# A change to a kernel

A Trainium2 kernel in raw Bass. Each change is traced through the code before it is run; then its result is given, and at the end why.

## The inputs

From the reference program:

~~~python
kernel_name = 'mk_decoder_postln_d1_seqx_r8_68d850'
~~~

The reference program's inputs, by name, type and shape:

~~~text
x: float32 [64, 64, 128]
ctx_768: float32 [64, 64, 96]
L0_attn_g1: float32 [128]
L0_attn_Wq: float32 [1024, 128]
L0_attn_Wkv: float32 [128, 128]
L0_attn_Wout: float32 [128, 1024]
L0_attn_g2: float32 [128]
L0_xattn_Wq: float32 [128, 1024]
L0_xattn_Wk: float32 [96, 1024]
L0_xattn_Wv: float32 [96, 1024]
L0_xattn_Wo: float32 [1024, 128]
L0_xattn_bo: float32 [128]
L0_ffn_Wr: float32 [8, 128]
L0_ffn_br: float32 [8]
L0_ffn_Wl1: float32 [8, 128, 512]
L0_ffn_bl1: float32 [8, 512]
L0_ffn_Wl2: float32 [8, 256, 128]
L0_ffn_bl2: float32 [8, 128]
L0_ffn_biases_N: float32 [8]
~~~

## The kernel

This version passes the check below. Parts that the changes do not touch are left out, as marked.

~~~python
from contextlib import ExitStack
import concourse.bass as bass
from concourse import mybir
F32 = mybir.dt.float32
F32R = mybir.dt.float32r
BF16 = mybir.dt.bfloat16
U32 = mybir.dt.uint32
ALU = mybir.AluOpType
ACT = mybir.ActivationFunctionType
AX = mybir.AxisListType
P = 128
D = 128
SEQ = 64
PB = P // SEQ
HEADS = 16
DH = 64
NBLK = HEADS * DH // P
# ... lines 18 to 20 left out
def later(t, n):
    return t >= n if isinstance(t, int) else True
def decoder(nc, x, ctxT, g1, wqT, wkvT, woutT, g2, xwq, xwk, xwvT, xwo, bo, wrT, br, wl1, bl1, wl2, bl2, bN, out, xbuf, zbuf):
    TOK = x.shape[0]
    T = TOK // P
    CD = ctxT.shape[0]
    NE = wrT.shape[1]
    HID = wl2.shape[2] * P
    NH = HID // P
    GT = 4
    G = T // GT
    GN = GT * P
    W = NBLK * P
# ... lines 34 to 44 stand in the diff
    with ctx:
        def sb(name, shape, dt=F32):
            return ctx.enter_context(nc.sbuf_tensor(name, shape, dt))
        def sem(name):
            return ctx.enter_context(nc.semaphore(name))
        bank = [ctx.enter_context(nc.psum_tensor(f"bank{i}", [P, 512], F32)) for i in range(8)]
        ident = sb("ident", [P, P])
# ... lines 52 to 54 left out
        ones = sb("ones", [P, 1])
# ... lines 56 to 74 left out
        early = sb("early", [P, 2 * W])
        xwvT_sb = early[:, 0:NBLK * CD].rearrange("p (a c) -> p a c", a=NBLK)
        xwo_sb = early[:, W:2 * W].rearrange("p (a d) -> p a d", a=NBLK)
        t_sb = early[:, 0:W].rearrange("p (b h) -> p b h", b=2)
        sg = early[:, W:W + W // 2].rearrange("p (b h) -> p b h", b=2)
        gg = early[:, W + W // 2:2 * W].rearrange("p (b h) -> p b h", b=2)
        vo_hi, vo_lo = sb("vo_hi", [CD, NVO, HW], F32R), sb("vo_lo", [CD, NVO, HW], F32R)
# ... lines 82 to 88 stand in the diff
        ve = sb("ve", [P, 2, 1])
        rs = sb("rs", [P, 2, 1])
        xn = sb("xn", [P, 2, D])
        xs = sb("xs", [P, 2, D])
# ... lines 93 to 101 left out
        QT = sb("QT", [P, 2, NBLK, P])
        KBD = sb("KBD", [P, 2, PB, NBLK, P])
        VBD = sb("VBD", [P, 2, PB, NBLK, P])
        PR = sb("PR", [P, 2, W])
# ... lines 106 to 121 left out
        xg = sb("xg", [P, K2, GT, ROW])
        blank = sb("blank", [P, ROW], U32)
        fT = sb("fT", [P, GT, P])
        iota8 = sb("iota8", [P, NE])
        tri_b, ones_b = sb("tri_b", [P, P], BF16), sb("ones_b", [P, P], BF16)
        topi = sb("topi", [P, GT, 8], U32)
        topf = sb("topf", [P, GT, 8])
        sc = sb("sc", [P, GT, NE])
# ... lines 130 to 137 left out
        before = sb("before", [P, G + 1, NE], BF16)
        where = sb("where", [P, K2, GT, NE])
        slot_f = sb("slot_f", [P, K2, GT])
        slot = sb("slot", [P, 2, K2, GT], U32)
        pex = sb("pex", [P, K2, GT, NE])
# ... lines 143 to 149 stand in the diff
        upto = sb("upto", [P, NE, NE])
        n_tok = sb("n_tok", [P, NE])
# ... lines 152 to 157 left out
        e_tab = sb("e_tab", [P, J], mybir.dt.int32)
        row_tab = sb("row_tab", [P, J], mybir.dt.int32)
        free = KBD[:, :, :, :, :].rearrange("p a b c d -> p (a b c d)")[:, 4096 - 1600:]
        past = free[:, 0:J * (NE - 1)].rearrange("p (j e) -> p j e", j=J)
# ... lines 162 to 179 stand in the diff
        frs = sb("frs", [P, 2, GT])
        fnb = sb("fnb", [P, 2, GT])
        block = ctx.enter_context(nc.Block())
        x_first, x_rest = sem("x_first"), sem("x_rest")
        w_in, w_out, w_vo, w_cross, w_ffn = sem("w_in"), sem("w_out"), sem("w_vo"), sem("w_cross"), sem("w_ffn")
        staged, split, consts = sem("staged"), sem("split"), sem("consts")
# ... lines 186 to 189 left out
        for src, rows, hi, lo in ((xwq, P, xwq_hi, xwq_lo), (xwk, CD, xwk_hi, xwk_lo)):
# ... lines 191 to 198 left out
        a = {n: sem("a_" + n) for n in (
            "stats", "rstd", "xn", "xT_ps", "xT", "xhi", "xlo", "kv", "q", "sq", "vS", "v", "ssq", "pow",
            "cap", "qn", "kn", "knT", "kbd", "qT_ps", "qT", "s", "exp", "sum", "norm", "pT_ps", "pT",
            "o", "oT", "y", "yS", "y1", "yrstd", "yn", "yr", "z1", "zrstd", "x1")}
        b = {n: sem("b_" + n) for n in (
            "vo", "vo_hi", "vo_lo", "zero", "ctx", "chi", "clo", "xs", "xT_ps", "xhi", "xlo", "q", "qT",
            "k", "kbd0", "kbd1", "kbd2", "kbd3", "u", "u0", "u1", "u2", "u3", "s", "max", "sub", "exp", "norm", "sum",
# ... lines 206 to 217 stand in the diff
            with eng.Fori(first // 2, T // 2 - 1) as j:
                body(2 * j, 0)
                body(2 * j + 1, 1)
            for i in range(T - 2, last + 1):
# ... lines 222 to 231 stand in the diff
                return
            fn(t, (q - back) % JB)
        def group_at(i, back):
            return (i - back) // GT if (i - back) % GT == 0 and 0 <= (i - back) // GT < G else None
# ... lines 236 to 267 left out
        def stage_of(fn, i, p, back):
            t = i - back
            if isinstance(t, int) and not 0 <= t < T:
                return
            fn(t, (p - back) % 2)
        @block.sync
        def _(sp):
# ... lines 275 to 288 left out
            sp.dma_start(xbuf.rearrange("(p a) d -> p a d", p=P),
                         blank[:, :].bitcast(F32).unsqueeze(1).broadcast_to([P, xbuf.shape[0] // P, ROW])).then_inc(w_ids, 16)
            sp.wait_ge(a["y"], T)
            sp.dma_start(arena[:, 0:NE * 2 * HID], bl1.partition_broadcast(P)).then_inc(hs["b1"], 16)
            def load_rows(t, q):
                row = nc.sync.value_load(row_tab[0:1, bass.ds(t, 1)], min_val=0, max_val=xbuf.shape[0] - P)
# ... lines 295 to 301 stand in the diff
            for n in range(2):
# ... lines 303 to 321 stand in the diff
            def ln_in(t, p):
                pool.wait_ge(a["stats"], 3 * t + 3)
                nc.gpsimd.tensor_tensor(rs[:, p, :], ve[:, p, :], mhalf[:, 0:1], ALU.pow).then_inc(a["rstd"], 1)
            nc.gpsimd.memset(ident[:, :], 1.0).then_inc(consts, 1)
# ... lines 326 to 333 left out
            nc.gpsimd.affine_select(out=ident[:, :], in_=ident[:, :], compare_op=ALU.is_equal, fill=0.0, base=0,
                                    pattern=[[-1, P]], channel_multiplier=1).then_inc(consts, 1)
# ... lines 336 to 338 left out
            for h in range(PB):
                pool.wait_ge(consts, 8 + h)
                c = causal[h * SEQ:(h + 1) * SEQ, :, :]
                nc.gpsimd.affine_select(out=c, in_=c, compare_op=ALU.is_ge, fill=FUTURE, base=0,
                                        pattern=[[0, HEADS // 2], [-1, SEQ]], channel_multiplier=1)\
                  .then_inc(consts, 1)
            pool.wait_ge(consts, 8 + PB)
            nc.gpsimd.affine_select(out=ident_b[:, :], in_=ident_b[:, :], compare_op=ALU.is_equal, fill=0.0, base=0,
                                    pattern=[[-1, P]], channel_multiplier=1).then_inc(consts, 1)
            pool.wait_ge(consts, 11)
            ln_in(0, 0)
# ... lines 350 to 359 stand in the diff
                           allow_small_or_imprecise_dtypes=True).then_inc(consts, 1)
            nc.gpsimd.iota(tile_no[:, :], pattern=[[1, J]], base=0, channel_multiplier=0,
                           allow_small_or_imprecise_dtypes=True).then_inc(consts, 1)
            nc.gpsimd.iota(tile_row[:, :], pattern=[[P, J]], base=0, channel_multiplier=0,
                           allow_small_or_imprecise_dtypes=True).then_inc(consts, 1)
            nc.gpsimd.dma_start(bo_sb[:, :], bo.partition_broadcast(P)).then_inc(w_cross, 16)
            nc.gpsimd.dma_start(wr_sb[:, :], wrT).then_inc(w_ffn, 16)
# ... lines 367 to 374 stand in the diff
                    pool.wait_ge(a["cap"], t)
# ... lines 376 to 408 left out
            def cross_tail(t, p):
                pool.wait_ge(b["z1"], 3 * t + 3)
                nc.gpsimd.tensor_tensor(rs3[:, :], ve3[:, :], mhalf[:, 0:1], ALU.pow).then_inc(b["zrstd"], 1)
            def cross(i, p):
                if p == 0 and has(i + 2):
# ... lines 414 to 476 stand in the diff
                    nc.gpsimd.tensor_tensor(frs[:, n % 2, :], fve[:, n % 2, :], mhalf[:, 0:GT], ALU.pow)\
                      .then_inc(o["rstd"], 1)
        @block.scalar
        def _(act):
# ... lines 481 to 598 left out
            def cross(i, p):
# ... lines 600 to 603 left out
                if p == 1 and has(i + 1):
# ... lines 605 to 613 stand in the diff
                    stage_of(b_pT, i, p, 2)
# ... lines 615 to 630 left out
                if isinstance(i, int) and i == 0:
                    for c in range(2):
                        p_T(T - 1, 1, c)
                    y_evac(T - 2, 0)
# ... lines 635 to 647 stand in the diff
                if g >= 1:
                    act.wait_ge(f["pex"], g)
# ... lines 650 to 667 left out
            def g_T(t, q):
                act.wait_ge(hs["T2"], t + 1)
                if later(t, 2):
                    act.wait_ge(hs["L2"], t - 1)
# ... lines 672 to 701 stand in the diff
            V.memset(seen[:, :], 0.0)
            V.memset(KBD[:, :, :, 0, :], 0.0)
            V.memset(VBD[:, :, :, 0, :], 0.0).then_inc(zeroed, 1)
            V.memset(KBD[:, :, :, 1:NBLK, :], 0.0).then_inc(b["zero"], 1)
            def split_slice(n):
                _, rows, hi, lo = slices[n]
# ... lines 708 to 793 left out
                V.tensor_scalar(ve3[:, :], mv3[:, 1:2], EPS, None, ALU.add).then_inc(a["z1"], 1)
# ... lines 795 to 867 left out
                V.tensor_scalar(ve3[:, :], mv3[:, 1:2], EPS, None, ALU.add).then_inc(b["z1"], 1)
# ... lines 869 to 873 left out
            def cross(i, p):
                if i == 1:
                    dve.wait_ge(a["pT_ps"], 2 * T)
                    dve.wait_ge(a["norm"], T)
# ... lines 878 to 887 stand in the diff
                stage_of(lambda t, q: b_max(t, q, 1), i, p, 1)
# ... lines 889 to 900 left out
                if i == 0:
                    body(T + 1, 1)
# ... lines 903 to 929 stand in the diff
                V.tensor_reduce(smax[:, :], sc[:, :, :], AX.X, ALU.max).then_inc(f["scored"], 1)
                dve.wait_ge(f["scored"], 2 * g + 2)
                if g >= 1:
                    dve.wait_ge(f["ex"], g)
                V.tensor_tensor(sh[:, :, :], sc[:, :, :], smax[:, :].unsqueeze(2).broadcast_to(shape), ALU.subtract)\
                 .then_inc(f["sh"], 1)
                dve.wait_ge(f["scored"], 2 * g + 1)
                for k in range(GT):
                    V.max(top[:, k, :], scb[:, k, :]).then_inc(f["top"], 1)
            def route_pick(g):
                shape = [P, K2, GT, NE]
                dve_wait(f["top"], GT * (g + 1))
                for k in range(GT):
                    m = V.max_index(topi[:, k, :], top[:, k, :], scb[:, k, :])
                m.then_inc(f["picks"], 1)
                dve.wait_ge(f["picks"], 4 * g + 1)
                V.tensor_copy(topf[:, :, :], topi[:, :, :]).then_inc(f["picks"], 1)
                dve.wait_ge(f["picks"], 4 * g + 2)
                V.tensor_tensor(pick[:, :, :, :], iota8[:, :].unsqueeze(1).unsqueeze(1).broadcast_to(shape),
                                topf[:, :, 0:K2].rearrange("p a k -> p k a").unsqueeze(3).broadcast_to(shape),
                                ALU.is_equal).then_inc(f["picks"], 1)
                dve.wait_ge(f["picks"], 4 * g + 3)
                if g >= 1:
                    dve.wait_ge(f["pos"], g)
                V.tensor_tensor(picked[:, :, :], pick[:, 0, :, :], pick[:, 1, :, :], ALU.add).then_inc(f["picked"], 1)
                dve.wait_ge(f["picked"], g + 1)
                V.tensor_reduce(here[:, :], picked[:, :, :].rearrange("p a e -> p e a"), AX.X, ALU.add)\
                 .then_inc(f["picks"], 1)
                dve.wait_ge(f["picks"], 4 * g + 4)
                V.tensor_tensor(before[:, g + 1, :], before[:, g, :], here[:, :], ALU.add).then_inc(f["before"], 1)
            def route_where(g):
# ... lines 961 to 969 stand in the diff
                V.tensor_reduce(slot_f[:, :, :], where[:, :, :, :], AX.X, ALU.add).then_inc(f["slot_f"], 1)
                dve.wait_ge(f["slot_f"], g + 1)
                V.tensor_copy(slot[:, g % 2, :, :], slot_f[:, :, :]).then_inc(f["slot"], 1)
            def route_gates(g):
                shape = [P, K2, GT, NE]
# ... lines 975 to 977 left out
                dve.wait_ge(f["pex"], g + 1)
                V.tensor_reduce(exk[:, :, :], pex[:, :, :, :], AX.X, ALU.add).then_inc(f["gates"], 1)
                dve.wait_ge(f["gates"], 3 * g + 1)
                V.tensor_tensor(es[:, :], exk[:, 0, :], exk[:, 1, :], ALU.add).then_inc(f["gates"], 1)
# ... lines 982 to 988 stand in the diff
            body(T, 0)
            for i in range(CROSS_END):
# ... lines 991 to 997 stand in the diff
                                steps[:, :].unsqueeze(1).broadcast_to([P, NE, T]), ALU.is_gt).then_inc(f["table"], 1)
                dve.wait_ge(f["table"], 2)
                V.tensor_reduce(n_til[:, :], over[:, :, :], AX.X, ALU.add).then_inc(f["table"], 1)
                dve.wait_ge(f["table"], 3)
# ... lines 1002 to 1004 left out
                V.tensor_reduce(til_end[:, :], til_to[:, :, :], AX.X, ALU.add).then_inc(f["table"], 1)
                dve.wait_ge(f["table"], 5)
                shape = [P, J, NE - 1]
                V.tensor_tensor(past[:, :, :], til_end[:, 0:NE - 1].unsqueeze(1).broadcast_to(shape),
                                tile_no[:, :].unsqueeze(2).broadcast_to(shape), ALU.is_le).then_inc(f["table"], 1)
                dve.wait_ge(f["table"], 6)
                V.tensor_reduce(e_f[:, :], past[:, :, :], AX.X, ALU.add).then_inc(f["table"], 1)
# ... lines 1012 to 1014 left out
                V.tensor_copy(e_tab[:, :], e_f[:, :]).then_inc(f["tab"], 1)
                dve.wait_ge(f["table"], 8)
                V.tensor_reduce(start_f[:, :], pastn[:, :, :], AX.X, ALU.add).then_inc(f["table"], 1)
# ... lines 1018 to 1024 left out
            def x_lo_slot(t, q):
# ... lines 1026 to 1028 left out
                V.tensor_tensor(xT_lo[:, q % 2, :], bank[q % 2][:, 0:P],
                                xT_hi[:, q % 2, :].bitcast(F32), ALU.subtract).then_inc(hs["xlo"], 1)
            def add_b1(t, q):
# ... lines 1032 to 1038 stand in the diff
                dve.wait_ge(hs["silu"], t + 1)
# ... lines 1040 to 1047 stand in the diff
            dve.wait_ge(f["tab"], 2)
            slot_tiles(dve, slot_tile)
# ... lines 1050 to 1068 stand in the diff
                    dve.wait_ge(o["st"], 3 * g + 2)
                    V.tensor_scalar(fve[:, g % 2, :], fmv[:, g % 2, :, 1], EPS, None, ALU.add).then_inc(o["st"], 1)
# ... lines 1071 to 1076 left out
        def _(pe):
            M = nc.tensor.matmul
# ... lines 1079 to 1141 left out
            def values(t, p, s):
# ... lines 1143 to 1247 left out
            def b_y(t, p, bk=1):
# ... lines 1249 to 1253 left out
                for k in range(NBLK):
                    for s in range(PB):
# ... lines 1256 to 1289 stand in the diff
                    M(at[:, tt + 1:GT, :], ones_b[:, :], picked[:, tt:tt + 1, :].broadcast_to([P, GT - 1 - tt, NE]),
                      start=False, stop=False)
                M(at, ones_b[:, :], before[:, g, :].unsqueeze(1).broadcast_to([P, GT, NE]), start=False, stop=True)\
# ... lines 1293 to 1302 stand in the diff
                    bx_T(i + 1, 0)
                    bx_T(i + 2, 1)
# ... lines 1305 to 1310 left out
                    for c in range(4):
                        b_k(i, c)
# ... lines 1313 to 1326 stand in the diff
                if isinstance(i, int) and i == 0:
# ... lines 1328 to 1341 left out
            pe.wait_ge(split, 2 * CROSS_SPLITS)
            pe.wait_ge(b["zero"], 1)
# ... lines 1344 to 1350 stand in the diff
            def layer1(t, q):
# ... lines 1352 to 1358 stand in the diff
            def g_T(t, q):
                pe.wait_ge(hs["g"], t + 1)
                if later(t, 2):
                    pe.wait_ge(hs["gT"], t - 1)
                for c in range(NH):
                    m = nc.tensor.transpose(bank[4 + q % 2][:, c * P:(c + 1) * P], gg[:, q % 2, c * P:(c + 1) * P], ident[:, :])
                m.then_inc(hs["T2"], 1)
# ... lines 1366 to 1380 stand in the diff
            pe.wait_ge(split, 2 * ALL_SPLITS)
            for c in range(NVO):
# ... lines 1383 to 1387 left out
def kernel(x, ctx_768, L0_attn_g1, L0_attn_Wq, L0_attn_Wkv, L0_attn_Wout, L0_attn_g2, L0_xattn_Wq, L0_xattn_Wk,
# ... lines 1389 to 1393 left out
    def lay(v, shape=None, order=None):
# ... lines 1395 to 1400 left out
    B, S, width = x.shape
    NE, _, H2 = L0_ffn_Wl1.shape
    arrays = {
# ... lines 1404 to 1420 left out
        "bl2": lay(L0_ffn_bl2, (-1,)),
        "bN": lay(L0_ffn_biases_N),
    }
    nc = bacc.Bacc("TRN2", target_bir_lowering=False, num_devices=1)
# ... lines 1425 to 1431 stand in the diff
    return r.results[0]["out"].reshape(B, S, width)
~~~

## The check

Each version is built for the chip and then run in the instruction-level simulator with its race detector on. The run must end, and the outputs must be finite and agree with the reference within bounds. A version can fail by a data race, a semaphore race, a deadlock, NaN or inf, wrong values, a read of memory that it has not written, or a refusal by the build. The simulator fills memory that was never written with NaN and refuses most reads of bytes that still belong to an earlier tile.

## Change 1, to the kernel above

~~~diff
--- before.py
+++ after.py
@@ -34,11 +34,12 @@
     HW = W // 2
     CAP = TOK
     K2 = 2
-    J = -(-(K2 * TOK // P + NE - 1) // 4) * 4
+    J = K2 * TOK // P + NE - 1
     JB = 4
     NOWHERE = 1 << 30
-    ROW = D + 1
-    XB = 8
+    ROW = D + 2
+    XB = 12
+    EB = 8
     NVO = HEADS * D // HW
     HVO = HEADS // NVO
     ctx = ExitStack()
@@ -82,7 +83,10 @@
         wr_sb = sb("wr_sb", [P, NE])
         wl1_hi, wl1_lo = sb("wl1_hi", [P, NE, 2 * HID], F32R), sb("wl1_lo", [P, NE, 2 * HID], F32R)
         wl2_sb = sb("wl2_sb", [P, NE, NH, D])
-        b2_sb = sb("b2_sb", [P, NE, D])
+        b2_sb = early[0:3, 0:W]
+        b2_up = early[0:3, W:W + W // 2].bitcast(BF16)
+        b2_part = sb("b2_part", [3, NE, D], BF16)
+        part = sb("part", [3, 3])
         X = sb("X", [P, T, D])
         st = sb("st", [P, 6])
         mv = sb("mv", [P, 2, 2])
@@ -143,7 +147,6 @@
         exk = sb("exk", [P, K2, GT])
         es = sb("es", [P, GT])
         er = sb("er", [P, GT])
-        gate = sb("gate", [P, G, K2, GT])
         eoff = sb("eoff", [P, NE])
         steps = sb("steps", [P, T])
         tile_no, tile_row = sb("tile_no", [P, J]), sb("tile_row", [P, J])
@@ -162,18 +165,14 @@
         pastn = free[:, 504:504 + J * (NE - 1)].rearrange("p (j e) -> p j e", j=J)
         over = free[:, 1008:1008 + NE * T].rearrange("p (e t) -> p e t", e=NE)
         til_to = free[:, 1264:1264 + NE * NE].rearrange("p (a e) -> p a e", a=NE)
-        y_sb = free[:, 1344:1344 + 2 * D].rearrange("p (b d) -> p b d", b=2)
-        xin = KBD[:, :, :, :, :].rearrange("p a b c d -> p (a b c d)")[:, 2 * GT * D:2 * GT * D + XB * ROW]\
+        xin = KBD[:, :, :, :, :].rearrange("p a b c d -> p (a b c d)")[:, 0:XB * ROW]\
             .rearrange("p (b d) -> p b d", b=XB)
         yb = PT[:, JB * D:2 * JB * D].rearrange("p (b d) -> p b d", b=JB)
         gT = stage[:, :].rearrange("p (b h) -> p b h", b=2)
-        zt = VBD[:, :, :, :, :].rearrange("p a b c d -> p (a b c d)")[:, 0:2 * GT * K2 * D]\
-            .rearrange("p (b a k d) -> p b a k d", b=2, a=GT, k=K2)
-        u0 = PR[:, :, :].rearrange("p a w -> p (a w)")[:, 0:2 * GT * D].rearrange("p (b a d) -> p b a d", b=2, a=GT)
-        ux = QT[:, :, :, :].rearrange("p a b c -> p (a b c)")[:, 0:2 * GT * D]\
-            .rearrange("p (b a d) -> p b a d", b=2, a=GT)
-        rr = KBD[:, :, :, :, :].rearrange("p a b c d -> p (a b c d)")[:, 0:2 * GT * D]\
-            .rearrange("p (b a d) -> p b a d", b=2, a=GT)
+        VBD_z = VBD[:, :, :, :, :].rearrange("p a b c d -> p (a b c d)")
+        z_pair = [v.rearrange("p (t k d) -> p t k d", t=2 * GT, k=K2) for v in (
+            VBD_z[:, 0:2 * W], VBD_z[:, 2 * W:4 * W], PR[:, :, :].rearrange("p a w -> p (a w)"),
+            QT[:, :, :, :].rearrange("p a b c -> p (a b c)"))]
         fst = sb("fst", [P, 2, GT, 6])
         fmv = sb("fmv", [P, 2, GT, 2])
         fve = sb("fve", [P, 2, GT])
@@ -206,12 +205,12 @@
             "pT_ps", "pT", "y", "r", "rb", "z1", "zrstd", "x2")}
         f = {n: sem("f_" + n) for n in (
             "xg", "T_ps", "T", "sc_ps", "sc", "scored", "sh", "ex", "top", "picks", "picked", "before", "pos", "where",
-            "slot_f", "slot", "pex", "gates", "gate", "sent0", "sent1", "table", "tab")}
+            "slot_f", "slot", "pex", "gates", "gate", "b2", "sent0", "sent1", "table", "tab")}
         hs = {n: sem("h_" + n) for n in (
             "x0", "x1", "x2", "x3", "T1", "xhi", "xlo", "L1", "t", "silu", "g", "T2", "gT",
             "L2", "y", "yb", "put0", "put1", "put2", "put3", "b1")}
         o = {n: sem("o_" + n) for n in (
-            "z0", "z1", "u0", "ux", "r", "st", "rstd", "nb", "yo", "out")}
+            "z0", "z1", "z2", "z3", "ux", "r", "st", "rstd", "nb", "yo", "out")}
         def pipeline(eng, body, first, last):
             for i in range(first):
                 body(i, i % 2)
@@ -222,10 +221,20 @@
                 body(i, i % 2)
         A_FIRST = 8
         CROSS_END = T + 9
-        CONSTS = 18
+        CONSTS = 19
+        ROUTE_BANK = 5
         def slot_tiles(eng, body):
             for i in range(-2, J + 4):
                 body(i, i % JB)
+        def put_wait(eng, t):
+            eng.wait_ge(hs[f"put{t % JB}"], 16 * (t // JB + 1))
+        def expert_numbers(eng_type, t, known):
+            n = min(EB, J - t)
+            _, values = nc.values_load_multi_w_load_instructions(
+                e_tab[0:1, t:t + n], engines=[eng_type], min_val=0, max_val=NE - 1,
+                skip_runtime_bounds_check_because="an entry counts which of NE - 1 bounds a tile lies past")
+            for k in range(n):
+                known[t + k] = values[k]
         def of_tile(fn, i, q, back):
             t = i - back
             if isinstance(t, int) and not 0 <= t < J:
@@ -295,7 +304,7 @@
                 if later(t, JB):
                     sp.wait_ge(hs["T1"], t - JB + 1)
                 if later(t, XB):
-                    sp.wait_ge(hs[f"put{q}"], 4 * (t - q - JB))
+                    put_wait(sp, t - XB)
                 sp.dma_start(xin[:, t % XB, :], xbuf[bass.ds(row, P), :]).then_inc(hs[f"x{q}"], 16)
             def slot_tile(i, q):
                 of_tile(load_rows, i, q, -2)
@@ -303,19 +312,15 @@
                 sp.wait_ge(f[f"sent{n}"], 16 * GT * K2 * (G // 2))
             sp.wait_ge(f["tab"], 2)
             slot_tiles(sp, slot_tile)
-            z_v = zbuf.rearrange("(t p k) d -> p t k d", p=P, k=K2)
+            z_v = zbuf.rearrange("(p t k) d -> p t k d", p=P, k=K2)
             out_v = out.rearrange("(t p) d -> p t d", p=P)
-            for q in range(JB):
-                sp.wait_ge(hs[f"put{q}"], 16 * (J // JB))
-            for g in range(G + 2):
-                if g < G:
-                    if g >= 2:
-                        sp.wait_ge(o["r"], g - 1)
-                    sp.dma_start(zt[:, g % 2, :, :, :], z_v[:, g * GT:(g + 1) * GT, :, :]).then_inc(o[f"z{g % 2}"], 16)
-                if g >= 2:
-                    n = g - 2
-                    sp.wait_ge(o["yo"], n + 1)
-                    sp.dma_start(out_v[:, n * GT:(n + 1) * GT, :], X[:, n * GT:(n + 1) * GT, :]).then_inc(o["out"], 16)
+            for t in range(J - JB, J):
+                put_wait(sp, t)
+            for n in range(G // 2):
+                sp.dma_start(z_pair[n], z_v[:, 2 * n * GT:2 * (n + 1) * GT, :, :]).then_inc(o[f"z{n}"], 16)
+            for g in range(G):
+                sp.wait_ge(o["yo"], g + 1)
+                sp.dma_start(out_v[:, g * GT:(g + 1) * GT, :], X[:, g * GT:(g + 1) * GT, :]).then_inc(o["out"], 16)
             sp.wait_ge(o["out"], 16 * G)
         @block.gpsimd
         def _(pool):
@@ -350,10 +355,13 @@
             nc.gpsimd.memset(tri_b[:, :], 1.0).then_inc(consts, 1)
             nc.gpsimd.memset(ones_b[:, :], 1.0)
             nc.gpsimd.memset(blank[:, 0:D], 0)
-            nc.gpsimd.memset(blank[:, D:ROW], NOWHERE).then_inc(consts, 1)
+            nc.gpsimd.memset(blank[:, D + 1:ROW], 0)
+            nc.gpsimd.memset(blank[:, D:D + 1], NOWHERE).then_inc(consts, 1)
             pool.wait_ge(consts, 13)
             nc.gpsimd.affine_select(out=tri_b[:, :], in_=tri_b[:, :], compare_op=ALU.is_gt, fill=0.0, base=0,
                                     pattern=[[1, P]], channel_multiplier=-1).then_inc(consts, 1)
+            nc.gpsimd.affine_select(out=part[:, :], in_=ones[0:3, :].broadcast_to([3, 3]), compare_op=ALU.is_equal, fill=0.0,
+                                    base=0, pattern=[[-1, 3]], channel_multiplier=1).then_inc(consts, 1)
             nc.gpsimd.iota(eoff[:, :], pattern=[[CAP, NE]], base=0, channel_multiplier=0,
                            allow_small_or_imprecise_dtypes=True).then_inc(consts, 1)
             nc.gpsimd.iota(steps[:, :], pattern=[[P, T]], base=0, channel_multiplier=0,
@@ -367,8 +375,6 @@
             nc.gpsimd.dma_start(br_sb[:, :], br.partition_broadcast(P)).then_inc(w_ffn, 16)
             nc.gpsimd.dma_start(bN_sb[:, :], bN.partition_broadcast(P)).then_inc(w_ffn, 16)
             nc.gpsimd.dma_start(wl2_sb[:, :, :, :], wl2).then_inc(w_ffn, 16)
-            nc.gpsimd.dma_start(b2_sb[:, :, :].rearrange("p n d -> p (n d)"), bl2.partition_broadcast(P))\
-              .then_inc(w_ffn, 16)
             def norms(t, p):
                 pool.wait_ge(a["ssq"], t + 1)
                 if later(t, 1):
@@ -414,63 +420,56 @@
                     fetch(i + 2, 0)
                     fetch(i + 3, 1)
                 stage_of(cross_tail, i, p, 3)
+                if (g := group_at(i, 11)) is not None:
+                    route_copy(g)
+                for n, part_of in ((12, (0, 1, 2)), (13, (3, 4, 5)), (14, (6, 7))):
+                    if (g := group_at(i, n)) is not None:
+                        for c in part_of:
+                            send(g, c)
                 stage_of(b_weights, i, p, 1)
                 if i == 0:
                     body(T + 1, 1)
                     body(T + 2, 0)
                 if i == 1:
                     body(T + 3, 1)
-                if (g := group_at(i, 11)) is not None:
-                    route_copy(g)
-                if (g := group_at(i, 12)) is not None:
-                    send(g)
             def route_copy(g):
                 pool.wait_ge(b["x2"], GT * (g + 1))
                 if g >= 1:
                     pool.wait_ge(f[f"sent{(g - 1) % 2}"], 16 * GT * K2 * ((g + 1) // 2))
                 if g == 0:
                     pool.wait_ge(w_ids, 16)
-                nc.gpsimd.iota(xg[:, :, :, D:ROW].bitcast(U32), pattern=[[1, K2], [K2 * P, GT], [0, 1]],
-                               base=K2 * P * GT * g, channel_multiplier=K2)
+                nc.gpsimd.iota(xg[:, :, :, D:D + 1].bitcast(U32), pattern=[[1, K2], [K2, GT], [0, 1]],
+                               base=K2 * GT * g, channel_multiplier=K2 * T)
                 for k in range(K2):
                     pool_copy(xg[:, k, :, 0:D], X[:, g * GT:(g + 1) * GT, :]).then_inc(f["xg"], 1)
-            def send(g):
-                pool.wait_ge(f["slot"], g + 1)
-                pool.wait_ge(f["xg"], K2 * (g + 1))
-                for tt in range(GT):
-                    for k in range(K2):
-                        at = bass.IndirectOffsetOnAxis(ap=slot[:, g % 2, k, tt:tt + 1], axis=0)
-                        nc.gpsimd.indirect_dma_start(out=xbuf, out_offset=at, in_=xg[:, k, tt, :], in_offset=None)\
-                          .then_inc(f[f"sent{g % 2}"], 16)
+            def send(g, n):
+                if n == 0:
+                    pool.wait_ge(f["slot"], g + 1)
+                    pool.wait_ge(f["gate"], g + 1)
+                    pool.wait_ge(f["xg"], K2 * (g + 1))
+                tt, k = n // K2, n % K2
+                at = bass.IndirectOffsetOnAxis(ap=slot[:, g % 2, k, tt:tt + 1], axis=0)
+                nc.gpsimd.indirect_dma_start(out=xbuf, out_offset=at, in_=xg[:, k, tt, :], in_offset=None)\
+                  .then_inc(f[f"sent{g % 2}"], 16)
+            pool.wait_ge(b["vo"], NVO)
+            nc.gpsimd.dma_start(b2_sb[:, :], bl2.partition_broadcast(3)).then_inc(w_ffn, 16)
             body(T, 0)
             for i in range(CROSS_END):
                 cross(i, i % 2)
-            def add_b2(t, q):
-                pool.wait_ge(hs["y"], t + 1)
-                if later(t, JB):
-                    pool.wait_ge(hs[f"put{q}"], 4 * (t - q))
-                e = nc.gpsimd.value_load(e_tab[0:1, bass.ds(t, 1)], min_val=0, max_val=NE - 1)
-                nc.gpsimd.tensor_tensor(yb[:, q, :], y_sb[:, q % 2, :],
-                                        b2_sb[:, bass.ds(e, 1), :].rearrange("p n d -> p (n d)"), ALU.add)\
-                  .then_inc(hs["yb"], 1)
             def put(t, q):
                 pool.wait_ge(hs["yb"], t + 1)
-                at = bass.IndirectOffsetOnAxis(ap=xin[:, t % XB, D:ROW].bitcast(U32), axis=0)
+                at = bass.IndirectOffsetOnAxis(ap=xin[:, t % XB, D:D + 1].bitcast(U32), axis=0)
                 nc.gpsimd.indirect_dma_start(out=zbuf, out_offset=at, in_=yb[:, q, :], in_offset=None,
                                              bounds_check=K2 * TOK - 1, oob_is_err=False).then_inc(hs[f"put{q}"], 16)
             def slot_tile(i, q):
-                of_tile(add_b2, i, q, 3)
-                of_tile(put, i, q, 3)
-            pool.wait_ge(f["tab"], 2)
-            pool.wait_ge(w_ffn, 80)
+                of_tile(put, i, q, 2)
             slot_tiles(pool, slot_tile)
             for g in range(G + 1):
                 if g < G:
-                    pool.wait_ge(o["u0"], GT * (g + 1))
-                    if g >= 2:
-                        pool.wait_ge(o["r"], g - 1)
-                    nc.gpsimd.tensor_tensor(ux[:, g % 2, :, :], u0[:, g % 2, :, :], X[:, g * GT:(g + 1) * GT, :], ALU.add)\
-                      .then_inc(o["ux"], 1)
+                    pool.wait_ge(o[f"z{g // 2}"], 16)
+                    here_g = slice(g % 2 * GT, (g % 2 + 1) * GT)
+                    nc.gpsimd.tensor_tensor(X[:, g * GT:(g + 1) * GT, :], X[:, g * GT:(g + 1) * GT, :],
+                                            z_pair[g // 2][:, here_g, 0, :], ALU.add).then_inc(o["ux"], 1)
                 if g >= 1:
                     n = g - 1
                     pool.wait_ge(o["st"], 3 * n + 3)
@@ -605,9 +604,6 @@
                     x_hi(i + 1, 0)
                     x_hi(i + 2, 1)
                 stage_of(lambda t, q: b_exp(t, q, 0), i, p, 1)
-                for c in range(2):
-                    if (g := group_at(i, 7 + c)) is not None:
-                        route_T(g, c)
                 if p == 1 and has(i + 1):
                     load_ctx(i + 1)
                 if p == 1:
@@ -635,13 +631,15 @@
                     for c in range(2):
                         o_T(T - 1, 1, c)
                     y_evac(T - 1, 1)
-                if (g := group_at(i, 10)) is not None:
+                if (g := group_at(i, 7)) is not None:
+                    route_T(g)
+                if (g := group_at(i, 9)) is not None:
                     route_exp(g)
-            def route_T(g, c):
-                act.wait_ge(f["T_ps"], 2 * g + c + 1)
+            def route_T(g):
+                act.wait_ge(f["T_ps"], g + 1)
                 if g >= 1:
-                    act.wait_ge(f["sc_ps"], 2 * (g - 1) + c + 1)
-                nc.scalar.activation(fT[:, 2 * c:2 * c + 2, :].rearrange("d a t -> d (a t)"), bank[1][:, P:3 * P], ACT.Copy)\
+                    act.wait_ge(f["sc_ps"], g)
+                nc.scalar.activation(fT[:, :, :].rearrange("d a t -> d (a t)"), bank[ROUTE_BANK][:, :], ACT.Copy)\
                   .then_inc(f["T"], 1)
             def route_exp(g):
                 act.wait_ge(f["sh"], g + 1)
@@ -672,30 +670,23 @@
                 nc.scalar.activation(gT[:, q % 2, :], bank[4 + q % 2][:, 0:HID], ACT.Copy).then_inc(hs["gT"], 1)
             def y_out(t, q):
                 act.wait_ge(hs["L2"], t + 1)
-                if later(t, 2):
-                    act.wait_ge(hs["yb"], t - 1)
-                nc.scalar.activation(y_sb[:, q % 2, :], bank[6 + q % 2][:, 0:D], ACT.Copy).then_inc(hs["y"], 1)
+                if later(t, JB):
+                    put_wait(act, t - JB)
+                nc.scalar.activation(yb[:, q, :], bank[6 + q % 2][:, 0:D], ACT.Copy, scale=xin[:, t % XB, D + 1:ROW])\
+                  .then_inc(hs["yb"], 1)
             def slot_tile(i, q):
                 of_tile(g_T, i, q, 2)
                 of_tile(y_out, i, q, 2)
                 of_tile(silu, i, q, 0)
                 of_tile(x_hi_slot, i, q, -2)
             slot_tiles(act, slot_tile)
-            for g in range(G + 1):
-                if g < G:
-                    act.wait_ge(o[f"z{g % 2}"], 16 * (g // 2 + 1))
-                    if g >= 2:
-                        act.wait_ge(o["ux"], g - 1)
-                    for tt in range(GT):
-                        nc.scalar.activation(u0[:, g % 2, tt, :], zt[:, g % 2, tt, 0, :], ACT.Copy,
-                                             scale=gate[:, g, 0, tt:tt + 1]).then_inc(o["u0"], 1)
-                if g >= 1:
-                    n = g - 1
-                    act.wait_ge(o["nb"], n + 1)
-                    for tt in range(GT):
-                        m = nc.scalar.activation(X[:, n * GT + tt, :], rr[:, n % 2, tt, :], ACT.Identity,
-                                                 bias=fnb[:, n % 2, tt:tt + 1], scale=frs[:, n % 2, tt:tt + 1])
-                    m.then_inc(o["yo"], 1)
+            for g in range(G):
+                act.wait_ge(o["nb"], g + 1)
+                here_g = g % 2 * GT
+                for tt in range(GT):
+                    m = nc.scalar.activation(X[:, g * GT + tt, :], z_pair[g // 2][:, here_g + tt, 1, :], ACT.Identity,
+                                             bias=fnb[:, g % 2, tt:tt + 1], scale=frs[:, g % 2, tt:tt + 1])
+                m.then_inc(o["yo"], 1)
         @block.vector
         def _(dve):
             V = nc.vector
@@ -878,10 +869,6 @@
                 pair = p == 0 and has(i)
                 stage_of(lambda t, q: b_max(t, q, 0), i, p, 1)
                 stage_of(b_tail_a, i, p, 3)
-                if (g := group_at(i, 9)) is not None:
-                    route_scores(g)
-                if (g := group_at(i, 12)) is not None:
-                    route_where(g)
                 if p == 1 and has(i + 1):
                     x_lo2(i + 1, 0)
                     x_lo2(i + 2, 1)
@@ -903,27 +890,39 @@
                     body(T + 2, 0)
                 if i == 1:
                     body(T + 3, 1)
+                if (g := group_at(i, 8)) is not None:
+                    route_scores(g)
                 if (g := group_at(i, 9)) is not None:
-                    route_max(g)
+                    route_pick(g)
                 if (g := group_at(i, 10)) is not None:
-                    route_pick(g)
-                if (g := group_at(i, 11)) is not None:
+                    route_where(g)
                     route_gates(g)
-                if (g := group_at(i, 12)) is not None:
-                    route_slots(g)
             dve.wait_ge(consts, CONSTS)
             V.tensor_scalar(before[:, 0, :], eoff[:, :], 1.0 / P, None, ALU.mult).then_inc(f["before"], 1)
             V.tensor_tensor(upto[:, :, :], iota8[:, :].unsqueeze(2).broadcast_to([P, NE, NE]),
                             iota8[:, :].unsqueeze(1).broadcast_to([P, NE, NE]), ALU.is_ge)
+            def split_b2():
+                out_of = b2_part[:, :, :].rearrange("r n d -> r (n d)")
+                dve.wait_ge(w_ffn, 80)
+                V.tensor_copy(b2_up[:, :], b2_sb[:, :]).then_inc(f["b2"], 1)
+                dve.wait_ge(f["b2"], 1)
+                V.tensor_tensor(b2_sb[:, :], b2_sb[:, :], b2_up[:, :], ALU.subtract)
+                V.tensor_scalar(out_of, b2_up[:, :], part[:, 0:1], None, ALU.mult).then_inc(f["b2"], 1)
+                dve.wait_ge(f["b2"], 2)
+                V.tensor_copy(b2_up[:, :], b2_sb[:, :]).then_inc(f["b2"], 1)
+                dve.wait_ge(f["b2"], 3)
+                V.scalar_tensor_tensor(out=out_of, in0=b2_up[:, :], scalar=part[:, 1:2], in1=out_of, op0=ALU.mult, op1=ALU.add)
+                V.tensor_tensor(b2_sb[:, :], b2_sb[:, :], b2_up[:, :], ALU.subtract).then_inc(f["b2"], 1)
+                dve.wait_ge(f["b2"], 4)
+                V.scalar_tensor_tensor(out=out_of, in0=b2_sb[:, :], scalar=part[:, 2:3], in1=out_of, op0=ALU.mult,
+                                       op1=ALU.add).then_inc(f["b2"], 1)
             def route_scores(g):
                 shape = [P, GT, NE]
                 if g == 0:
                     dve.wait_ge(w_ffn, 80)
-                dve.wait_ge(f["sc_ps"], 2 * (g + 1))
-                V.tensor_tensor(sc[:, :, :], bank[1][:, 3 * P:3 * P + GT * NE].rearrange("p (a b) -> p a b", a=GT),
+                dve.wait_ge(f["sc_ps"], g + 1)
+                V.tensor_tensor(sc[:, :, :], bank[ROUTE_BANK][:, 0:GT * NE].rearrange("p (a b) -> p a b", a=GT),
                                 br_sb[:, :].unsqueeze(1).broadcast_to(shape), ALU.add).then_inc(f["sc"], 1)
-            def route_max(g):
-                shape = [P, GT, NE]
                 dve.wait_ge(f["sc"], g + 1)
                 V.tensor_tensor(scb[:, :, :], sc[:, :, :], bN_sb[:, :].unsqueeze(1).broadcast_to(shape), ALU.add)\
                  .then_inc(f["scored"], 1)
@@ -961,9 +960,8 @@
                 shape = [P, K2, GT, NE]
                 dve.wait_ge(f["pos"], g + 1)
                 V.tensor_tensor(where[:, :, :, :], pick[:, :, :, :],
-                                bank[1][:, 3 * P + GT * NE:3 * P + 2 * GT * NE].rearrange("p (a b) -> p a b", a=GT)
+                                bank[ROUTE_BANK][:, GT * NE:2 * GT * NE].rearrange("p (a b) -> p a b", a=GT)
                                 .unsqueeze(1).broadcast_to(shape), ALU.mult).then_inc(f["where"], 1)
-            def route_slots(g):
                 dve.wait_ge(f["where"], g + 1)
                 if g >= 2:
                     dve.wait_ge(f[f"sent{g % 2}"], 16 * GT * K2 * (g // 2))
@@ -982,7 +980,10 @@
                 dve.wait_ge(f["gates"], 3 * g + 2)
                 V.reciprocal(er[:, :], es[:, :]).then_inc(f["gates"], 1)
                 dve.wait_ge(f["gates"], 3 * g + 3)
-                V.tensor_tensor(gate[:, g, :, :], exk[:, :, :], er[:, :].unsqueeze(1).broadcast_to([P, K2, GT]), ALU.mult)\
+                if g >= 1:
+                    dve.wait_ge(f[f"sent{(g - 1) % 2}"], 16 * GT * K2 * ((g + 1) // 2))
+                V.tensor_tensor(xg[:, :, :, D + 1:ROW], exk[:, :, :].unsqueeze(3),
+                                er[:, :].unsqueeze(1).unsqueeze(3).broadcast_to([P, K2, GT, 1]), ALU.mult)\
                  .then_inc(f["gate"], 1)
             x_lo2(0, 0)
             x_lo2(1, 1)
@@ -991,7 +992,7 @@
                 cross(i, i % 2)
             def tables():
                 dve.wait_ge(f["pos"], G)
-                V.tensor_tensor(n_tok[:, :], bank[1][:, 3 * P + 2 * GT * NE:3 * P + 2 * GT * NE + NE], eoff[:, :],
+                V.tensor_tensor(n_tok[:, :], bank[ROUTE_BANK][:, 2 * GT * NE:2 * GT * NE + NE], eoff[:, :],
                                 ALU.subtract).then_inc(f["table"], 1)
                 dve.wait_ge(f["table"], 1)
                 V.tensor_tensor(over[:, :, :], n_tok[:, :].unsqueeze(2).broadcast_to([P, NE, T]),
@@ -1032,7 +1033,7 @@
                 dve.wait_ge(hs["L1"], t + 1)
                 if later(t, 2):
                     dve.wait_ge(hs["g"], t - 1)
-                e = nc.vector.value_load(e_tab[0:1, bass.ds(t, 1)], min_val=0, max_val=NE - 1)
+                e = known[t]
                 V.tensor_tensor(t_sb[:, q % 2, :], bank[2 + q % 2][:, :],
                                 b1_sb[:, bass.ds(e, 1), :].rearrange("p n h -> p (n h)"), ALU.add).then_inc(hs["t"], 1)
             def gates(t, q):
@@ -1040,8 +1041,11 @@
                 if later(t, 2):
                     dve.wait_ge(hs["T2"], t - 1)
                 V.tensor_tensor(gg[:, q % 2, :], sg[:, q % 2, :], t_sb[:, q % 2, HID:2 * HID], ALU.mult).then_inc(hs["g"], 1)
+            known = {}
             def slot_tile(i, q):
                 of_tile(gates, i, q, 1)
+                if i % EB == 0 and i < J:
+                    expert_numbers(mybir.EngineType.DVE, i, known)
                 of_tile(add_b1, i, q, 0)
                 of_tile(x_lo_slot, i, q, -2)
             dve.wait_ge(hs["b1"], 16)
@@ -1050,19 +1054,15 @@
             for g in range(G + 1):
                 if g < G:
                     dve.wait_ge(o["ux"], g + 1)
-                    dve.wait_ge(o[f"z{g % 2}"], 16 * (g // 2 + 1))
+                    z1 = z_pair[g // 2][:, g % 2 * GT:(g % 2 + 1) * GT, 1, :]
+                    V.tensor_tensor(z1, z1, X[:, g * GT:(g + 1) * GT, :], ALU.add).then_inc(o["r"], 1)
+                    dve.wait_ge(o["r"], g + 1)
+                    for tt in range(GT):
+                        m = V.bn_stats(fst[:, g % 2, tt, :], z1[:, tt, :])
+                    m.then_inc(o["st"], 1)
+                    dve.wait_ge(o["st"], 3 * g + 1)
                     if g >= 2:
                         dve.wait_ge(o["yo"], g - 1)
-                    for tt in range(GT):
-                        m = V.scalar_tensor_tensor(out=rr[:, g % 2, tt, :], in0=zt[:, g % 2, tt, 1, :],
-                                                   scalar=gate[:, g, 1, tt:tt + 1], in1=ux[:, g % 2, tt, :],
-                                                   op0=ALU.mult, op1=ALU.add)
-                    m.then_inc(o["r"], 1)
-                    dve.wait_ge(o["r"], g + 1)
-                    for tt in range(GT):
-                        m = V.bn_stats(fst[:, g % 2, tt, :], rr[:, g % 2, tt, :])
-                    m.then_inc(o["st"], 1)
-                    dve.wait_ge(o["st"], 3 * g + 1)
                     for tt in range(GT):
                         m = V.bn_aggr(fmv[:, g % 2, tt, :], fst[:, g % 2, tt, :])
                     m.then_inc(o["st"], 1)
@@ -1256,34 +1256,27 @@
                         m = M(bank[bk][s * SEQ:(s + 1) * SEQ, 0:D], PT[:, k * P + s * SEQ:k * P + (s + 1) * SEQ],
                               VBD[:, p, s, k, :], start=(k == 0), stop=(k == NBLK - 1))
                 m.then_inc(b["y"], 1)
-            def route_T(g, c):
-                pe.wait_ge(b["x2"], GT * g + 2 * c + 2)
-                pe.wait_ge(b["r"], min(GT * g + 5 + c, T))
-                if c == 1 and g >= 1:
+            def route_T(g):
+                pe.wait_ge(b["x2"], GT * (g + 1))
+                if g >= 1:
                     pe.wait_ge(f["where"], g)
-                if 2 * g + c >= 1:
-                    pe.wait_ge(f["T"], 2 * g + c)
-                for tt in range(2):
-                    m = nc.tensor.transpose(bank[1][:, (1 + tt) * P:(2 + tt) * P], X[:, GT * g + 2 * c + tt, :], ident[:, :])
+                for tt in range(GT):
+                    m = nc.tensor.transpose(bank[ROUTE_BANK][:, tt * P:(tt + 1) * P], X[:, GT * g + tt, :], ident[:, :])
                 m.then_inc(f["T_ps"], 1)
-            def route_scores(g, c):
-                pe.wait_ge(f["T"], 2 * g + c + 1)
-                if g >= 1:
-                    pe.wait_ge(f["sc"], g)
-                else:
+            def route_scores(g):
+                pe.wait_ge(f["T"], g + 1)
+                if g == 0:
                     pe.wait_ge(w_ffn, 80)
-                for tt in range(2 * c, 2 * c + 2):
-                    m = M(bank[1][:, 3 * P + tt * NE:3 * P + (tt + 1) * NE], fT[:, tt, :], wr_sb[:, :], start=True, stop=True)
+                for tt in range(GT):
+                    m = M(bank[ROUTE_BANK][:, tt * NE:(tt + 1) * NE], fT[:, tt, :], wr_sb[:, :], start=True, stop=True)
                 m.then_inc(f["sc_ps"], 1)
             def route_places(g):
                 pe.wait_ge(f["picked"], g + 1)
                 pe.wait_ge(f["before"], g + 1)
-                if g >= 1:
-                    pe.wait_ge(f["where"], g)
-                at = bank[1][:, 3 * P + GT * NE:3 * P + 2 * GT * NE].rearrange("p (a e) -> p a e", a=GT)
+                at = bank[ROUTE_BANK][:, GT * NE:2 * GT * NE].rearrange("p (a e) -> p a e", a=GT)
                 if g == G - 1:
                     pe.wait_ge(f["before"], G + 1)
-                    M(bank[1][:, 3 * P + 2 * GT * NE:3 * P + 2 * GT * NE + NE], ones_b[:, :], before[:, G, :],
+                    M(bank[ROUTE_BANK][:, 2 * GT * NE:2 * GT * NE + NE], ones_b[:, :], before[:, G, :],
                       start=True, stop=True)
                 M(at, tri_b[:, :], picked[:, :, :], start=True, stop=False)
                 for tt in range(GT - 1):
@@ -1293,10 +1286,10 @@
                     .then_inc(f["pos"], 1)
             def cross(i, p):
                 stage_of(lambda t, q: b_s(t, q, 0), i, p, 1)
+                for n, read in ((8, "T"), (9, "sc"), (11, "where")):
+                    if (g := group_at(i, n)) is not None and i < T + 2:
+                        pe.wait_ge(f[read], g + 1)
                 stage_of(b_pT, i, p, 2)
-                for c in range(2):
-                    if (g := group_at(i, 7 + c)) is not None:
-                        route_T(g, c)
                 if p == 0 and has(i):
                     b_q(i, 0)
                 if p == 1 and has(i + 1):
@@ -1313,14 +1306,13 @@
                 if p == 1 and has(i):
                     for c in (1, 2, 3):
                         b_uv(i - 1, 0, c)
-                for c in range(2):
-                    if (g := group_at(i, 7 + c)) is not None:
-                        route_scores(g, c)
-                if (g := group_at(i, 11)) is not None:
+                stage_of(b_y, i, p, 2)
+                if (g := group_at(i, 7)) is not None:
+                    route_T(g)
+                if (g := group_at(i, 8)) is not None:
+                    route_scores(g)
+                if (g := group_at(i, 10)) is not None:
                     route_places(g)
-                if (g := group_at(i, 9)) is not None:
-                    pe.wait_ge(f["sc"], g + 1)
-                stage_of(b_y, i, p, 2)
                 if p == 1 and has(i):
                     for c in range(NVO):
                         b_uv(i, 1, c)
@@ -1344,7 +1336,7 @@
             for i in range(CROSS_END):
                 cross(i, i % 2)
             def x_T_slot(t, q):
-                pe.wait_ge(hs[f"x{q}"], 4 * (t - q) + 16)
+                pe.wait_ge(hs[f"x{q}"], 16 * (t // JB + 1))
                 if later(t, 2):
                     pe.wait_ge(hs["xlo"], t - 1)
                 nc.tensor.transpose(bank[q % 2][:, 0:P], xin[:, t % XB, 0:D], ident[:, :]).then_inc(hs["T1"], 1)
@@ -1352,7 +1344,7 @@
                 pe.wait_ge(hs["xlo"], t + 1)
                 if later(t, 2):
                     pe.wait_ge(hs["t"], t - 1)
-                e = nc.tensor.value_load(e_tab[0:1, bass.ds(t, 1)], min_val=0, max_val=NE - 1)
+                e = known[t]
                 three(bank[2 + q % 2][:, :], xT_hi[:, q % 2, :], xT_lo[:, q % 2, :],
                       wl1_hi[:, bass.ds(e, 1), :].rearrange("d n h -> d (n h)"),
                       wl1_lo[:, bass.ds(e, 1), :].rearrange("d n h -> d (n h)")).then_inc(hs["L1"], 1)
@@ -1366,15 +1358,19 @@
             def layer2(t, q):
                 pe.wait_ge(hs["gT"], t + 1)
                 if later(t, 2):
-                    pe.wait_ge(hs["y"], t - 1)
-                e = nc.tensor.value_load(e_tab[0:1, bass.ds(t, 1)], min_val=0, max_val=NE - 1)
+                    pe.wait_ge(hs["yb"], t - 1)
+                e = known[t]
                 for c in range(NH):
-                    m = M(bank[6 + q % 2][:, 0:D], gT[:, q % 2, c * P:(c + 1) * P],
-                          wl2_sb[:, bass.ds(e, 1), c, :].rearrange("h n d -> h (n d)"), start=(c == 0), stop=(c == NH - 1))
-                m.then_inc(hs["L2"], 1)
+                    M(bank[6 + q % 2][:, 0:D], gT[:, q % 2, c * P:(c + 1) * P],
+                          wl2_sb[:, bass.ds(e, 1), c, :].rearrange("h n d -> h (n d)"), start=(c == 0), stop=False)
+                M(bank[6 + q % 2][:, 0:D], ones_b[0:3, :], b2_part[:, bass.ds(e, 1), :].rearrange("r n d -> r (n d)"),
+                  start=False, stop=True).then_inc(hs["L2"], 1)
+            known = {}
             def slot_tile(i, q):
                 of_tile(g_T, i, q, 2)
                 of_tile(layer1, i, q, 0)
+                if (i + 1) % EB == 0 and i + 1 < J:
+                    expert_numbers(mybir.EngineType.PE, i + 1, known)
                 of_tile(layer2, i, q, 2)
                 of_tile(x_T_slot, i, q, -2)
             pe.wait_ge(w_ffn, 80)
@@ -1425,7 +1421,7 @@
     args = [nc.dram_tensor(f"in_{n}", v.shape, F32, kind="ExternalInput").ap() for n, v in arrays.items()]
     out = nc.dram_tensor("out", (B * S, width), F32, kind="ExternalOutput").ap()
     rows = NE * B * S + 8 * P
-    xbuf = nc.dram_tensor("xbuf", (rows, width + 1), F32, kind="Internal").ap()
+    xbuf = nc.dram_tensor("xbuf", (rows, width + 2), F32, kind="Internal").ap()
     zbuf = nc.dram_tensor("zbuf", (2 * B * S, width), F32, kind="Internal").ap()
     decoder(nc, *args, out, xbuf, zbuf)
     r = run_bass_kernel_spmd(nc, [{f"in_{n}": v for n, v in arrays.items()}], core_ids=[0])
~~~

### Trace

1. The hunks in order.
 - Constants: `J` loses its rounding, `ROW` is D+2, `XB` is 12, `EB` is 8.
 - SBUF: `b2_sb` and `b2_up` become views of `early` rows 0:3. `b2_part` [3, NE, D] BF16 and `part` [3, 3] are new. `gate`, `y_sb`, `zt`, `u0`, `ux` and `rr` go. `xin` moves to KBD column 0, and `z_pair` covers VBD, PR and QT.
 - Semaphores: `f["b2"]`, `z2` and `z3` are added. `CONSTS` is 19, `ROUTE_BANK` is 5, and `put_wait` and `expert_numbers` are new.
 - Sync: put waits, four z loads, output stores.
 - Pool: `part`, the later `bl2` DMA, row ids, sends in parts, `add_b2` removed, residual add in X.
 - Scalar: a single `route_T`, `y_out` writes `yb` scaled by the gate, final loop.
 - Vector: routing regrouped, `split_b2` defined, gate written into `xg`, batched expert loads, final loop.
 - Tensor: routing in bank 5, bias matmul in `layer2`, batched expert loads.
 - Host: `xbuf` width + 2.

2. Sizes. The old views put `pastn` at 504 with J*(NE-1) columns before it, and `over` at 1008 with NE*T = 256 columns. That gives NE = 8, T = 32, G = 8, with old J = 72. New J is 64 + 7 = 71. `xin` takes 12*130 = 1560 columns, below the table area that starts at 4096 - 1600 = 2496. Each `z_pair` view needs 8*2*128 = 2048 columns. VBD has 4096 and PR and QT 2048 each, so four views fit G//2 = 4.

3. Do the zbuf ids agree with the new read? Pool writes base 2*4*g, channel multiplier 2*32 and patterns [1,2], [2,4], so the id is 64p + 2t + k. Sync reads `"(p t k) d -> p t k d"`, the same formula. They agree for g = 0, g = 4 and g = 7 (last t = 31, id 64p+63).

4. Is an `xin` slot reused while a put still needs its id or gate? Tile 12 waits `put_wait(sp, 0)`, put0 >= 16. Tile 70 waits for tile 58: put2 >= 16*(14+1) = 240, its fifteenth increment. `y_out` reads the gate before `yb` is incremented, and `put` waits for `yb`, so the put's completion covers both readers. The slot is free.

5. Can two puts in flight fill one count? `y_out(4)` waits put0 >= 16 before it writes `yb` slot 0 and increments, and `put(4)` waits yb >= 5. Only one put per semaphore is outstanding. The last tiles 67..70 wait 16*17 = 272 on put3 and 16*18 = 288 on put0, put1 and put2. For J = 71, put0, put1 and put2 serve 18 tiles each and put3 serves 17. The counts match.

6. Does the gate land in `xg` before the send? Vector writes `xg[..., D+1:ROW]` after the wait on `sent{(g-1)%2}`; at g = 1 that is sent0 >= 64, the eight sends of group 0 give 128. Counting again: 16*GT*K2*((1+1)//2) = 16*8*1 = 128, so 64 was wrong and the wait is full. `send` waits `f["gate"]`, `f["slot"]` and `f["xg"]`. Columns D and D+1 are disjoint for the two writers.

7. Are `blank` and the constants ordered? The memset of column D+1 precedes the one of column D, whose increment is counted. The Pool share per core covers the same partitions. `part` adds one increment, and CONSTS goes from 18 to 19.

8. Does the batched expert load cover each use? PE at i = -1 loads tiles 0..7, and `layer1(0)` comes at i = 0. At i = 7 it loads 8..15, and `layer2(5)` still finds `known[5]`. At i = 63 it loads 64..70, n = 7. DVE loads at i = 0, 8, ..., 64 before `add_b1`. Every index is present. The builder's register capacity does not show in the printed lines.

9. Routing in bank 5. PE waits T at 8, sc at 9 and where at 11 ahead of `b_pT`. `route_T(g)` comes after `b_y`, and for g >= 1 waits where >= g. `route_scores` overwrites transposes only after T >= g+1. The groups themselves are ordered. Other users of bank 5 stand in left-out lines.

10. Who loads the bias? `pool.wait_ge(b["vo"], NVO)` precedes the DMA into `early[0:3, 0:W]`, 8*128 = 1024 columns. It supplies the fifth w_ffn increment, so `w_ffn >= 80` can be reached. The old readers of `early` are covered as far as `b["vo"]` counts them.

11. Who writes `b2_part` before `layer2` reads it? The new matmul is `M(bank[6 + q % 2][:, 0:D], ones_b[0:3, :], b2_part[:, bass.ds(e, 1), :]..., start=False, stop=True)`. The only writers are the `tensor_scalar` and two `scalar_tensor_tensor` lines through `out_of`, all within `def split_b2():`. Is that function called? The name is new, so only an added line can call it. step's added Vector lines in `cross` call `route_scores`, `route_pick` and `route_where`. After the definitions come `x_lo2`, `body` and the `cross` loop, unchanged. The `slot_tile` and final loops add only `expert_numbers` and z work. No added line calls `split_b2()`. Unchanged left-out lines cannot hold a call to a name that did not exist.

12. Could another name reach those bytes? `b2_part` is its own `sb` tensor, not a view of `early`. The `bl2` DMA fills only `b2_sb`. PE has no wait on `f["b2"]` either, so nothing stalls: the semaphore is never incremented and never awaited outside the uncalled body. PE reaches tile 0's `layer2` at i = 2 and reads three partitions of 128 bf16 never written. The simulator has NaN there.

13. Operands of the bias matmul: both bf16, K = 3 from partition 0, output 128 fp32 columns in one bank, accumulating onto the group opened with `start=(c == 0)`. The Trainium skill's PSUM page says a later matmul without the first flag adds where the bit is set, so the unwritten value cannot be masked.

14. Weighing. Slot reuse, ids, put counts, gate and expert indices close. Bank 5 rests partly on unseen lines, and is at most possible. The never-written `b2_part` is certain on every schedule at the first slot tile. The forecast is a failure by a read of unwritten memory.

Verdict before the run: it reads memory that it has not written, or goes out of bounds (chance of passing: 3 in 100).

### Result

The version deadlocked.

~~~text
DeadlockException: Deadlock detected!
simulate(): machine quiescent with 13 timeline(s) still parked — deadlock:
  The program has branches, so an instruction said to be still to come may never run.
  Core 0: SP is stuck at I-90 (EventSemaphore, just before kernel.py:303): f_sent1 (Sem208) is 432 and must be >= 512. Everything found on this core that adds to it has run; PL I-1916 (DMACopy, kernel.py:452) is the last in program order.
  Core 0: PL is stuck at I-1919 (RegisterMove, just before kernel.py:462): h_yb (Sem226) is 0 and must be >= 1. ACT I-4079 (Activation, kernel.py:675) would add 1, but comes 10 instructions after I-4063, where ACT is stuck; 70 more instructions would add to it.
  Core 0: DVE is stuck at I-
~~~

## Trying a fix

SP waits for `f_sent1` >= 512, which is 32 sends of 16, but 432 is 27. `send` now runs at offsets 12, 13 and 14. `CROSS_END = T + 9` makes i = 40 the last, so group 7 issues parts 0, 1, 2 at 40; those due at 41 and 42 never run. Five are lost, the missing 80. SP loads no slot tile, so PL's `h_yb` stays 0; the message is cut at DVE. The spread-out sends set it off. Pool needs two more passes; only its `cross` is printed whole, so `CROSS_END` stays for the others. The same slip, work never issued, leaves `split_b2` uncalled, as step 11 found: DVE must call it before `t_sb` reuses `early`, and PE must await its fifth increment.

~~~diff
--- before.py
+++ after.py
@@ -455,5 +455,5 @@
             nc.gpsimd.dma_start(b2_sb[:, :], bl2.partition_broadcast(3)).then_inc(w_ffn, 16)
             body(T, 0)
-            for i in range(CROSS_END):
+            for i in range(CROSS_END + 2):
                 cross(i, i % 2)
             def put(t, q):
@@ -1049,4 +1049,6 @@
                 of_tile(add_b1, i, q, 0)
                 of_tile(x_lo_slot, i, q, -2)
+            split_b2()
+            dve.wait_ge(f["b2"], 5)
             dve.wait_ge(hs["b1"], 16)
             dve.wait_ge(f["tab"], 2)
@@ -1375,4 +1377,5 @@
                 of_tile(x_T_slot, i, q, -2)
             pe.wait_ge(w_ffn, 80)
+            pe.wait_ge(f["b2"], 5)
             pe.wait_ge(split, 2 * ALL_SPLITS)
             for c in range(NVO):
~~~

At i = 41 and 42 Pool issues parts 3 to 7 of group 7 and nothing else, since the other stages are out of range; `f_sent1` reaches 512. `split_b2` has five increments, needs only `w_ffn` at 80 and constants already awaited, and precedes every slot write to `early`. PE's wait cannot form a cycle, because DVE needs no slot work first. The risk lies in `split_b2` and the slot and final phases, none of which has run yet, and in left-out lines. Chance of passing: 80 in 100.

The patched version passed the check.

The run confirms that both repairs together suffice in the check; no hunk ran alone, and none ran on a chip. The patch cures the lost sends and the missing call. "PE must await its fifth increment" is false: DVE awaits it before it raises `hs["xlo"]`, for which `layer1(0)` waits ahead of `layer2(0)`. PE's own wait is order beyond need.

## Why change 1 failed

A wait for at least a count can end only if increments adding up to it are issued, and a stage at offset n reaches the last group at i = n + GT * (G - 1). That is arithmetic in the code. The passing kernel called `send(g)` whole at offset 12, at i = 40, inside the loop. A chip would hang as well (not run). Separately, defining `split_b2` issues nothing: its call must precede the bias matmul, with an order from its last write.

The trace in hindsight. Step 6 stopped short. Its count of "the eight sends of group 0" is right, but it never asked whether the last group's sends are all issued. Step 1 reduced the schedule to "sends in parts", and no step set the three offsets against the unchanged `CROSS_END`, although step 2 had already derived G and T.

Step 12 claimed that PE reaches tile 0's `layer2`. It does not in this version: `SP` stops before `slot_tiles`, so `gT` never comes. Step 14's "certain on every schedule" fails for the same reason.

Step 11 did find a real second fault, hidden behind the deadlock. The patched version adds the call after DVE's `cross` loop. What the check reports with Pool's loop lengthened and the call still missing is not run.

To carry over. When work in a software pipeline moves to a later offset, compute the trip on which the last group reaches it and compare that with the loop's bound. Then compare the increments actually issued with the final wait.
